# A change to a kernel

A Trainium2 kernel in Tile for eight cores. Each change is traced through the code before it is run; then its result is given, and at the end why.

## The inputs

From the reference program:

~~~python
kernel_name = 'mk_hybrid_d1_jaxref_r8_0cd0e3'
~~~

The reference program's inputs, by name, type and shape, before any split over the cores:

~~~text
L0_attn_a_x: bfloat16 [4, 512, 128]
L0_attn_a_proj_w: bfloat16 [2, 128, 512]
L0_attn_a_proj_b: bfloat16 [2, 512]
L0_attn_a_reto_w: bfloat16 [2, 128, 128]
L0_attn_a_reto_b: bfloat16 [2, 128]
L0_attn_a_ln1_g: bfloat16 [2, 128]
L0_attn_a_ln1_b: bfloat16 [2, 128]
L0_attn_a_ln2_g: bfloat16 [2, 128]
L0_attn_a_ln2_b: bfloat16 [2, 128]
L0_attn_a_ffn1_w: bfloat16 [2, 128, 512]
L0_attn_a_ffn1_b: bfloat16 [2, 512]
L0_attn_a_ffn2_w: bfloat16 [2, 512, 128]
L0_attn_a_ffn2_b: bfloat16 [2, 128]
L0_attn_a_lnf_g: bfloat16 [128]
L0_attn_a_lnf_b: bfloat16 [128]
L0_attn_b_Wq: bfloat16 [16, 128, 8]
L0_attn_b_Wk: bfloat16 [16, 128, 8]
L0_attn_b_Wv: bfloat16 [16, 128, 8]
L0_attn_b_Wo: bfloat16 [128, 128]
L0_attn_b_bo: bfloat16 [128]
L0_ffn_gate_w: bfloat16 [128, 8]
L0_ffn_w1: bfloat16 [8, 128, 512]
L0_ffn_w3: bfloat16 [8, 128, 512]
L0_ffn_w2: bfloat16 [8, 512, 128]
~~~

## The kernel

This version passes the check below.

~~~python
from contextlib import ExitStack
import numpy as np
import ml_dtypes
from concourse import mybir
import concourse.bass as bass
AF = mybir.ActivationFunctionType
ALU = mybir.AluOpType
AX = mybir.AxisListType
F32 = mybir.dt.float32
BF = mybir.dt.bfloat16
HF = mybir.dt.float16
NEG = -1e30
EPS = 1e-5
def input_shard_spec():
    return {"L0_attn_a_x": (("core_a", "core_b"), None, None)}
def _tables():
    gamma = np.float32(1.0) - np.float32(2.0) ** (-5.0 - np.arange(16, dtype=np.float32))
    g = np.repeat(gamma.astype(np.float64), 8)
    hd = np.arange(128)
    r = np.arange(128)
    var = ((hd[:, None] % 32) // 8 == np.arange(4)[None, :]).astype(np.float64)
    block = (hd[:, None] // 8 == hd[None, :] // 8).astype(np.float64)
    ident = np.eye(128)
    tri = (r[None, :] >= r[:, None]).astype(np.float64)
    onesexp = np.broadcast_to((np.arange(32)[None, :] // 8 == np.arange(4)[:, None]).astype(np.float64).reshape(1, 128), (128, 128))
    causal_n = np.where(r[None, :] <= r[:, None], 0.0, NEG)
    cb = np.concatenate([onesexp, ident, causal_n, causal_n.T], axis=1)
    tq = g[:, None] ** r[None, :]
    tk = (g[:, None] ** -r[None, :].astype(float))[:, None, :] * var[:, :, None]
    tkl = g[None, :] ** (128.0 - r[:, None])
    ch = np.concatenate([ident, tq, tk.reshape(128, 512), tkl, tri, block], axis=1)
    pf, ck = [], []
    for half in (0, 1):
        one = np.ones(128)
        co = np.stack([one * half, g**128, one if half == 0 else g**256, one * half], 1)
        ck.append((tkl[:, None, :] * co.T[None, :, :]).reshape(128, 512))
        aug = np.zeros((128, 5))
        aug[9::32, 0] = -60000.0
        aug[10::32, 1] = -60000.0
        aug[8::32, 2:5] = 1.0
        aug[9::32, 3] = 60000.0 * (half == 0)
        aug[10::32, 4] = 60000.0 * (half == 0)
        pf.append(np.concatenate([co, aug], axis=1))
    return cb.astype(ml_dtypes.bfloat16), ch.astype(np.float16), np.stack(pf).astype(np.float32), np.stack(ck).astype(np.float16)
def kernel(tc, ins, outs):
    nc = tc.nc
    V, S, T, G, SP = nc.vector, nc.scalar, nc.tensor, nc.gpsimd, nc.sync
    out = outs[0]
    I = {k.replace("L0_attn_a_", "a_").replace("L0_attn_b_", "b_").replace("L0_ffn_", "f_"): v for k, v in ins.items()}
    cb_np, ch_np, pf_np, ck_np = _tables()
    cb_d, ch_d, pf_d = nc.inline_tensor(cb_np, "cb"), nc.inline_tensor(ch_np, "ch"), nc.inline_tensor(pf_np, "pf")
    ck_d = nc.inline_tensor(ck_np, "ck")
    pid = nc.partition_id()
    half = pid % 2
    peer = (pid // 2) * 2 + (1 - half)
    groups = [list(range(8))]
    with (
        tc.sbuf_pool(name="const", bufs=1) as cp,
        tc.sbuf_pool(name="work", bufs=2) as wp,
    ):
        P = {}
        def pools(nbig, nsm, nacc, fp=True, np1=0):
            es = ExitStack()
            if nbig:
                P["big"] = es.enter_context(tc.psum_pool(name="pbig", bufs=nbig))
            if np1:
                P["p1"] = es.enter_context(tc.psum_pool(name="pp1", bufs=np1))
            P["sm"] = es.enter_context(tc.psum_pool(name="psm", bufs=nsm))
            if nacc:
                P["acc"] = es.enter_context(tc.psum_pool(name="pacc", bufs=nacc))
            P["fp"] = None
            if fp:
                pr = es.enter_context(tc.psum_pool(name="pres", bufs=1))
                P["res"] = pr.tile([128, 512], F32, name="res", tag="res")[:, 0:256]
            return es
        def big():
            return P["big"].tile([128, 1024], F32, name="big", tag="big")
        def small(dt=F32, pool="sm"):
            return P[pool].tile([128, 512], dt, name="sm", tag=pool)
        def smallb():
            return small(BF)
        def smallh():
            return small(HF)
        es = pools(2, 3, 0)
        def load(shape, dt, src, name, eng=SP):
            t = cp.tile(shape, dt, name=name)
            eng.dma_start(out=t[:], in_=src)
            return t
        brow = cp.tile([128, 2, 512], BF, name="brow")
        b1r = cp.tile([128, 2, 512], BF, name="b1r")
        V.memset(brow[:], 0.0)
        V.memset(b1r[:], 0.0)
        x0 = cp.tile([128, 4, 128], BF, name="x0")
        xd = I["a_x"][0].rearrange("(c p) d -> p c d", p=128)
        offs = [half, 1 - half, half + 2, 3 - half]
        SP.dma_start(out=x0[:, 0:2, :], in_=xd[:, 0:2, :])
        S.dma_start(out=x0[:, 2:4, :], in_=xd[:, 2:4, :])
        S.preload_act_table(AF.Gelu)
        ch0 = load([128, 256], HF, ch_d[:, 0:256], "ch0")
        ch = load([128, ch_np.shape[1] - 256], HF, ch_d[:, 256:], "cht")
        vec = cp.tile([12, 128], BF, name="vec")
        S.dma_start(out=vec[0:2, :], in_=I["a_ln1_g"][:, :])
        S.dma_start(out=vec[2:4, :], in_=I["a_ln1_b"][:, :])
        G.dma_start(out=vec[4:12, :], in_=I["a_proj_b"][:, :].rearrange("l (c d) -> (l c) d", c=4))
        pw = cp.tile([128, 2, 512], BF, name="pw")
        SP.dma_start(out=pw[:, 0, :], in_=I["a_proj_w"][0])
        SP.dma_start(out=brow[0:1], in_=I["a_proj_b"][:, :].unsqueeze(0))
        ck = load([128, 512], HF, ck_d[bass.ds(half, 1), :, :].rearrange("o p f -> p (o f)"), "ckt")
        pf = load([128, pf_np.shape[2]], F32, pf_d[bass.ds(half, 1), :, :].rearrange("o p f -> p (o f)"), "pft")
        rw = load([128, 2, 128], BF, I["a_reto_w"][:, :, :].rearrange("l d f -> d l f"), "rw")
        rows = cp.tile([128, 2, 128], BF, name="rows")
        rrow = load([1, 2, 128], BF, I["a_reto_b"][:, :].unsqueeze(0), "rrow")
        rr0 = load([128, 128], BF, I["a_reto_b"][0].unsqueeze(0).broadcast_to([128, 128]), "rr0")
        vec2 = cp.tile([4, 128], BF, name="vec2")
        SP.dma_start(out=vec2[0:2, :], in_=I["a_ln2_g"][:, :])
        SP.dma_start(out=vec2[2:4, :], in_=I["a_ln2_b"][:, :])
        SP.dma_start(out=b1r[0:1], in_=I["a_ffn1_b"][:, :].unsqueeze(0))
        f1 = cp.tile([128, 2, 512], BF, name="f1")
        SP.dma_start(out=f1[:, 0, :], in_=I["a_ffn1_w"][0])
        f2 = cp.tile([128, 2, 4, 128], BF, name="f2")
        SP.dma_start(out=f2[:, 0], in_=I["a_ffn2_w"][0].rearrange("(p c) d -> p c d", c=4))
        frow = load([1, 2, 128], BF, I["a_ffn2_b"][:, :].unsqueeze(0), "frow")
        SP.dma_start(out=pw[:, 1, :], in_=I["a_proj_w"][1])
        SP.dma_start(out=f1[:, 1, :], in_=I["a_ffn1_w"][1])
        SP.dma_start(out=f2[:, 1], in_=I["a_ffn2_w"][1].rearrange("(p c) d -> p c d", c=4))
        SP.dma_start(out=rows[:, 0, :], in_=I["a_lnf_g"][:].unsqueeze(0).broadcast_to([128, 128]))
        SP.dma_start(out=rows[:, 1, :], in_=I["a_lnf_b"][:].unsqueeze(0).broadcast_to([128, 128]))
        lnf = rows
        gwb = load([128, 8], BF, I["f_gate_w"][:, :], "gwb")
        cb = load(list(cb_np.shape), BF, cb_d[:, :], "cbt")
        w1 = load([128, 8, 512], BF, I["f_w1"][:, :, :].rearrange("e d f -> d e f"), "w1")
        w3 = load([128, 8, 512], BF, I["f_w3"][:, :, :].rearrange("e d f -> d e f"), "w3")
        w2 = load([128, 8, 4, 128], BF, I["f_w2"][:, :, :].rearrange("e (p c) d -> p e c d", c=4), "w2")
        wqkv = cp.tile([128, 3, 16, 8], BF, name="wqkv")
        for k, nm in enumerate(("b_Wq", "b_Wk", "b_Wv")):
            SP.dma_start(out=wqkv[:, k, :, :], in_=I[nm][:, :, :].rearrange("h d k -> d h k"))
        wo = load([128, 128], BF, I["b_Wo"][:, :], "wo")
        bo = load([128, 128], BF, I["b_bo"][:].unsqueeze(0).broadcast_to([128, 128]), "bo")
        onesexp = cb[:, 0:128].rearrange("p (i c) -> p i c", i=4)
        identb, mN, mT = cb[:, 128:256], cb[:, 256:384], cb[:, 384:512]
        ident, tq = ch0[:, 0:128], ch0[:, 128:256]
        tk = ch[:, 0:512].rearrange("p (i n) -> p i n", i=4)
        tkl, tri, block = ch[:, 512:640], ch[:, 640:768], ch[:, 768:896]
        co = lambda c: pf[:, c:c + 1]
        aug = lambda c: pf[:, 4 + c:5 + c]
        def fill(n):
            p = small()
            for _ in range(n):
                T.matmul(p[:, 0:256], lhsT=ident, rhs=ch0[:], start=True, stop=True)
        def table(func, dep):
            tt = wp.tile([128, 1], F32, name="tbl", tag="tbl")
            S.activation(tt[:], dep, func, scale=0.0)
        id32 = cp.tile([128, 128], F32, name="id32")
        ones = cp.tile([128, 256], HF, name="ones")
        G.memset(ones[:], 0.0)
        G.memset(ones[0:1, :], 1.0)
        mhalf = cp.tile([128, 4], F32, name="mhalf")
        G.memset(mhalf[:], -0.5)
        vT = cp.tile([128, 16], F32, name="vT")
        hb = cp.tile([128, 2], F32, name="hb")
        vxr = cp.tile([128, 2, 2, 544], HF, name="vxr")
        V.memset(vxr[:, 0], 0.0)
        sink = cp.tile([128, 4], F32, name="sink")
        sinka = cp.tile([128, 8], F32, name="sinka")
        for o in offs:
            V.memset(sink[:, bass.ds(o, 1)], 0.0)
        S.copy(sinka[:, bass.ds(peer, 1)], ones[:, 0:1])
        sinkp = cp.tile([128, 4], F32, name="sinkp")
        for o in offs[::2]:
            G.memset(sinkp[:, bass.ds(o, 1)], 0.0)
        vxa = cp.tile([128, 4, 544], HF, name="vxa")
        nmx = cp.tile([128, 2, 4, 128], HF, name="nmx")
        wx = cp.tile([128, 2, 4, 128], BF, name="wx")
        def diag(v):
            return v.rearrange("p (i x) -> p i x", x=136)[:, :, 0:128].rearrange("p i (j c) -> p i j c", c=32)[:, :, :, 0:8]
        def heads(v):
            return v.rearrange("p (j i d) -> p i j d", i=4, d=8)
        ET = mybir.EngineType
        def stats(x, n, tag, sel=None):
            st = wp.tile([128, n, 6], F32, name="st" + tag, tag="st")
            mv = wp.tile([128, n, 2], F32, name="mv" + tag, tag="mv")
            for t in range(n):
                V.bn_stats(st[:, t, :], x[:, t, :])
            for t in range(n):
                V.bn_aggr(mv[:, t, :], st[:, t, :] if sel is None else sel(st, t))
            return mv
        def rsqrt(mv, n, tag, mul=None, add=EPS):
            ve = wp.tile([128, n], F32, name="ve" + tag, tag="ve")
            if mul is None:
                V.tensor_scalar(ve[:], mv, add, None, ALU.add)
            else:
                V.tensor_scalar(ve[:], mv, mul, add, ALU.mult, ALU.add)
            rs = wp.tile([128, n], F32, name="rs" + tag, tag="rs")
            G.tensor_tensor(rs[:], ve[:], mhalf[:, 0:n], ALU.pow)
            return rs
        def center(x, mv, rs, n, tag, fine=False, sel=lambda x, t: x[:, t, :], then=None):
            xc = wp.tile([128, n, 128], HF, name="xc" + tag, tag="xc%d" % n)
            dg = wp.tile([128, n, 128], HF, name="dg" + tag, tag="dg%d" % n)
            for t in range(n):
                V.tensor_scalar(xc[:, t, :], sel(x, t), mv[:, t, 0:1], None, ALU.subtract)
            if fine:
                xl = wp.tile([128, n, 128], HF, name="xl" + tag, tag="xl%d" % n)
                for t in range(n):
                    V.scalar_tensor_tensor(xl[:, t, :], x[:, t, :], mv[:, t, 0:1], xc[:, t, :], ALU.subtract, ALU.subtract)
            if then:
                then()
            ps = [small(), small()]
            for t in range(n):
                d = ps[t % 2][:, t // 2 * 128:t // 2 * 128 + 128]
                V.tensor_scalar(dg[:, t, :], ident, rs[:, t:t + 1], None, ALU.mult)
                T.matmul(d, lhsT=xc[:, t, :], rhs=dg[:, t, :], start=True, stop=not fine)
                if fine:
                    T.matmul(d, lhsT=xl[:, t, :], rhs=dg[:, t, :], start=False, stop=True)
            return ps
        def ln_T(x, n, tag, fine=False):
            mv = stats(x, n, tag)
            return center(x, mv, rsqrt(mv[:, :, 1], n, tag), n, tag, fine)
        def bias_row(r):
            T.matmul(P["res"][:], lhsT=ones[0:1, 0:128], rhs=r.unsqueeze(1).broadcast_to([1, 2, 128]), start=False, stop=False, skip_group_check=True)
        def two(p):
            return p[:, 0:256].rearrange("p (t c) -> p t c", t=2)
        def affine(dst, ps, g_, b_):
            V.tensor_scalar(dst[0], ps[0], g_, b_, ALU.mult, ALU.add)
            S.activation(dst[1], ps[1], AF.Identity, bias=b_, scale=g_)
        xs = cp.tile([128, 2, 128], F32, name="xs")
        ubuf = cp.tile([128, 2, 128], HF, name="ubuf")
        uall = cp.tile([128, 8, 256], HF, name="uall")
        def retention(l, src):
            nt = 4 if l == 0 else 2
            own = [0, 2] if l == 0 else [0, 1]
            pbias = lambda c: vT[:, 4 + 4 * l + c:5 + 4 * l + c]
            xr = wp.tile([128, 2, 128], F32, name="xr", tag="xr")
            xT = wp.tile([128, nt, 128], HF, name="xT%d" % l)
            kvs = [0, 1, 3] if l == 0 else [0, 1]
            kvw = 256 if l == 0 else 512
            def kvbias():
                ks = [big()] + ([small()] if l == 0 else [])
                for u in range(len(kvs)):
                    T.matmul(kvp(ks, u)[:, 0:256], lhsT=ones[:, 0:128], rhs=brow[:, l, 128:384], start=(l == 1 or u % 2 == 0), stop=False, skip_group_check=True)
                if l == 0:
                    T.matmul(ks[1][:, 384:512], lhsT=ones[:, 0:128], rhs=brow[:, l, 256:384], start=False, stop=False, skip_group_check=True)
                return ks
            def kvp(ks, u):
                if l == 1:
                    return ks[0][:, u * 512:u * 512 + 256]
                return ks[u // 2][:, u % 2 * 256:u % 2 * 256 + 256]
            if l == 0:
                sel = lambda x, t: x[:, bass.ds(offs[t], 1), :].rearrange("p o f -> p (o f)")
                def vecs():
                    vt = small()
                    T.matmul(vt[:, 0:12], lhsT=vec[:], rhs=ident[0:12, 0:12], start=True, stop=True)
                    S.copy(vT[:, 0:12], vt[:, 0:12])
                    S.copy(id32[:], ident)
                    S.mul(hb[:], vT[:, 4:12].rearrange("p (l c) -> p l c", l=2)[:, :, 3], 0.5)
                mv = stats(x0, 4, "0", sel)
                rs00 = rsqrt(mv[:, :, 1], 4, "00", 1.0 + EPS, EPS * EPS)
                fill(8)
                ps = center(x0, mv, rs00, 4, "0", sel=sel, then=vecs)
                pk = kvbias()
                rs = rsqrt(mv[:, 0::2, 1], 2, "01")
                affine([xT[:, 0::2, :], xT[:, 1::2, :]], [two(p) for p in ps], vT[:, l:l + 1], vT[:, 2 + l:3 + l])
                for t in range(2):
                    G.tensor_copy(xs[:, t, :], sel(x0, 2 * t))
                for t in range(2):
                    G.tensor_scalar(xr[:, t, :], xs[:, t, :], mv[:, 2 * t, 0:1], rs[:, t:t + 1], ALU.subtract, ALU.mult)
                G.tensor_tensor(xr[:], xr[:], rr0[:].unsqueeze(1).broadcast_to([128, 2, 128]), ALU.add)
            else:
                pk = kvbias()
                fill(7)
                ps = ln_T(src, 2, "a1")
                fill(3)
                affine([xT[:, 0, :], xT[:, 1, :]], [p[:, 0:128] for p in ps], vT[:, l:l + 1], vT[:, 2 + l:3 + l])
            xo_ap = xT[:, 0::2, :] if l == 0 else xT[:]
            kn = wp.tile([128, 4, 128], HF, name="kn", tag="kn")
            vn = wp.tile([128, 3, 128], HF, name="vn", tag="vn")
            vx = vxr[:, l]
            qk = small()
            kx = wp.tile([128, 4, 2, 128], HF, name="kx")
            qT = wp.tile([128, 2, 128], HF, name="qT")
            scT = wp.tile([128, 2, 4, 4, 128], HF, name="scT")
            xob = wp.tile([128, 256], HF, name="xob")
            th = wp.tile([128, 256], HF, name="th")
            gt = wp.tile([128, 256], HF, name="gt")
            sR = wp.tile([128, 4, 128], HF, name="sR", tag="sR")
            res = P["res"]
            def kxe(t):
                V.scalar_tensor_tensor(kx[:, :, t, :], qk[:, 256 + t * 128:384 + t * 128].unsqueeze(1).broadcast_to([128, 4, 128]), pbias(1), tk, ALU.add, ALU.mult)
            def qeva():
                V.scalar_tensor_tensor(qT[:], two(qk), pbias(0), tq.unsqueeze(1).broadcast_to([128, 2, 128]), ALU.add, ALU.mult)
            def kv(u):
                return kvp(pk, u)[:, 0:128]
            def vv(u):
                return kvp(pk, u)[:, 128:256]
            def kvmm():
                for u, t in enumerate(kvs):
                    T.matmul(kvp(pk, u), lhsT=xT[:, t, :], rhs=pw[:, l, 128:384], start=False, stop=True, skip_group_check=True)
                if l == 0:
                    T.matmul(vv(3), lhsT=xT[:, 2, :], rhs=pw[:, l, 256:384], start=False, stop=True, skip_group_check=True)
            def score(t, jp):
                p = big()
                for i in range(4):
                    for j in (2 * jp, 2 * jp + 1):
                        T.matmul(p[:, j % 2 * 512 + i * 128: j % 2 * 512 + (i + 1) * 128], lhsT=kx[32 * j:32 * j + 32, i, t, :], rhs=qT[32 * j:32 * j + 32, t, :], start=True, stop=True)
                return scT[:, t, 2 * jp:2 * jp + 2].rearrange("p j i n -> p (j i) n"), p[:].rearrange("p (a n) -> p a n", n=128), jp
            def mask(a):
                d, sp, which = a
                if which == 0:
                    V.tensor_tensor(d, sp, tri.unsqueeze(1).broadcast_to([128, 8, 128]), ALU.mult)
                else:
                    for h in (slice(0, 4), slice(4, 8)):
                        S.copy(d[:, h], sp[:, h])
                        G.affine_select(out=d[:, h], in_=d[:, h], pattern=[[0, 4], [1, 128]], compare_op=ALU.is_ge, fill=0.0, base=0, channel_multiplier=-1)
            def gmm():
                pxo = small()
                T.matmul(pxo[:, 0:256], lhsT=pw[:, l, 384:512], rhs=xo_ap, start=True, stop=True)
                return pxo
            def gate(pxo):
                S.activation(xob[:], pxo[:, 0:256], AF.Identity, bias=pbias(3))
                S.activation(th[:], pxo[:, 0:256], AF.Tanh, bias=hb[:, l:l + 1], scale=0.5)
            def resid(t):
                T.matmul(res[:, t * 128:(t + 1) * 128], lhsT=id32[:], rhs=xr[:, t, :], start=(t == 0), stop=False, skip_group_check=True)
            def av(t, jp):
                for i in range(4):
                    for j in jp:
                        T.matmul(ret[32 * j:32 * j + 32, t * 128:(t + 1) * 128], lhsT=vx[:, t, 128 * i + 32 * j:128 * i + 32 * j + 32], rhs=scT[:, t, j, i, :], start=(t == 0 and i == 0), stop=False, skip_group_check=True, tile_position=(0, 32 * j))
            def inter(R, t):
                T.matmul(ret[:, t * 128:(t + 1) * 128], lhsT=R, rhs=qT[:, t, :], start=False, stop=False, skip_group_check=True)
            def gated():
                V.scalar_tensor_tensor(gt[:], th[:], 1.0, xob[:], ALU.add, ALU.mult)
            if l == 0:
                T.matmul(qk[:, 256:512], lhsT=pw[:, l, 128:256], rhs=xo_ap, start=True, stop=True)
                T.matmul(qk[:, 0:256], lhsT=pw[:, l, 0:128], rhs=xo_ap, start=True, stop=True)
                kvmm()
                kxe(0)
                for u in range(2):
                    S.copy(vn[:, u, :], vv(u))
                S.copy(diag(vx[:, 0]), heads(vv(0)))
                qeva()
                V.tensor_tensor(kn[:, 3, :], kv(2), ck[:, 384:512], ALU.mult)
                S.copy(vn[:, 2, :], vv(2))
                S.copy(diag(vx[:, 1]), heads(vv(3)))
                m = score(0, 1)
                pxo = gmm()
                mask(m)
                for c, u in enumerate((1, 0, 1)):
                    V.tensor_tensor(kn[:, c, :], kv(u), ck[:, c * 128:(c + 1) * 128], ALU.mult)
                m = score(0, 0)
                kxe(1)
                gate(pxo)
                pu = small()
                T.matmul(pu[:, 0:128], lhsT=kn[:, 0, :], rhs=vn[:, 1, :], start=True, stop=True)
                for c, u in ((1, 0), (2, 1), (3, 2)):
                    T.matmul(pu[:, 128:256], lhsT=kn[:, c, :], rhs=vn[:, u, :], start=(c == 1), stop=(c == 3))
                mask(m)
                m1 = score(1, 1)
                mask(m1)
                resid(0)
                m2 = score(1, 0)
                resid(1)
                V.tensor_tensor(sR[:, 0:2], two(pu), block.unsqueeze(1).broadcast_to([128, 2, 128]), ALU.mult)
                mask(m2)
                gated()
                vt = small()
                T.matmul(vt[:, 0:4], lhsT=vec2[:], rhs=ident[0:4, 0:4], start=True, stop=True)
                S.copy(vT[:, 12:16], vt[:, 0:4])
                ret = small()
                av(0, range(4))
                for t in range(2):
                    inter(sR[:, t], t)
                av(1, (2, 3))
                av(1, (0, 1))
            else:
                T.matmul(qk[:, 256:512], lhsT=pw[:, l, 128:256], rhs=xo_ap, start=True, stop=True)
                T.matmul(qk[:, 0:256], lhsT=pw[:, l, 0:128], rhs=xo_ap, start=True, stop=True)
                kvmm()
                kxe(0)
                qeva()
                for u in (0, 1):
                    S.copy(vn[:, u, :], vv(u))
                for u in range(2):
                    S.copy(diag(vx[:, u]), heads(vv(u)))
                for u in range(2):
                    V.tensor_tensor(kn[:, u, :], kv(u), tkl, ALU.mult)
                pxo = gmm()
                fill(2)
                m = score(0, 1)
                pu = small()
                for u in range(2):
                    T.matmul(pu[:, u * 128:(u + 1) * 128], lhsT=kn[:, u, :], rhs=vn[:, u, :], start=True, stop=True)
                kxe(1)
                V.tensor_tensor(ubuf[:], two(pu), block.unsqueeze(1).broadcast_to([128, 2, 128]), ALU.mult)
                with tc.collective(replica_groups=groups, shared_outs=[uall[:]], sems=1, stream="u") as cc:
                    (recv,) = cc.sems
                    n = cc.remote_dma_broadcast_einops(uall[:], ubuf[:].rearrange("p t c -> p (t c)"), remote_sem=recv, repeat="R p f -> S p R f")
                    cc.wait_inc(recv, n, acquire=[uall[:]])
                gate(pxo)
                mask(m)
                m = score(0, 0)
                mask(m)
                fill(3)
                m1 = score(1, 1)
                mask(m1)
                m2 = score(1, 0)
                gated()
                mask(m2)
                S.activation(sR[:, 1], ubuf[:, 0], AF.Copy, scale=co(1))
                for c, u in ((0, 0), (2, 0), (3, 1)):
                    S.activation(sR[:, c], uall[:, bass.ds(peer, 1), u * 128:(u + 1) * 128].rearrange("p o f -> p (o f)"), AF.Copy, scale=co(c))
                bias_row(rrow[:, l, :])
                ret = small()
                av(0, range(4))
                inter(sR[:, 1], 1)
                fill(2)
                av(1, (2, 3))
                av(1, (0, 1))
                for c in (0, 2, 3):
                    inter(sR[:, c], min(c, 1))
            gd = wp.tile([128, 256], HF, name="gd")
            for t in range(2):
                c = slice(t * 128, (t + 1) * 128)
                V.scalar_tensor_tensor(gd[:, c], ret[:, c], 0.5, gt[:, c], ALU.mult, ALU.mult)
                T.matmul(res[:, c], lhsT=gd[:, c], rhs=rw[:, l, :], start=False, stop=True, skip_group_check=True)
            return two(res)
        def ffn(l, src):
            res = P["res"]
            ph = [big(), big()]
            b1v = b1r[:, l, :].rearrange("p (q c) -> p c q", c=4)
            for c in range(4):
                T.matmul(ph[c // 2][:, c % 2 * 256:c % 2 * 256 + 256], lhsT=b1v[:, c, :], rhs=ones[:], start=(c % 2 == 0), stop=False, skip_group_check=True)
            fill(5)
            ps = ln_T(src, 2, "f%d" % l)
            fill(3)
            if l == 1:
                for k in range(2):
                    for i in range(4):
                        G.tensor_copy(wx[:, k, i].rearrange("p (j c) -> p j c", j=4)[:, :, 0:8], wqkv[:, k].rearrange("p (j i) d -> p i j d", i=4)[:, i])
            xT2 = wp.tile([128, 256], HF, name="xT2")
            affine([xT2[:, 0:128], xT2[:, 128:256]], [p[:, 0:128] for p in ps], vT[:, 12 + l:13 + l], vT[:, 14 + l:15 + l])
            hh = wp.tile([128, 4, 256], HF, name="hh")
            f1v = f1[:, l, :].rearrange("p (q c) -> p c q", c=4)
            for h in range(2):
                for c in (2 * h, 2 * h + 1):
                    T.matmul(ph[h][:, c % 2 * 256:c % 2 * 256 + 256], lhsT=f1v[:, c, :], rhs=xT2[:], start=False, stop=True, skip_group_check=True)
                S.activation(hh[:, 2 * h:2 * h + 2, :], ph[h][:, 0:512].rearrange("p (c n) -> p c n", c=2), AF.Gelu)
            bias_row(frow[:, l, :])
            for c in range(4):
                for t in range(2):
                    T.matmul(res[:, t * 128:(t + 1) * 128], lhsT=hh[:, c, t * 128:(t + 1) * 128], rhs=f2[:, l, c, :], start=False, stop=(c == 3), skip_group_check=True)
            if l == 0:
                V.memset(vxr[:, 1], 0.0)
                V.memset(wx[:], 0.0)
                V.memset(nmx[:], 0.0)
            else:
                V.memset(vxa[:], 0.0)
            return two(res)
        x0b = cp.tile([128, 2, 128], F32, name="x0b")
        x1 = cp.tile([128, 2, 128], F32, name="x1")
        with tc.manual_schedule(engines={ET.PE, ET.DVE, ET.Activation, ET.Pool}):
            xp = None
            for l in range(2):
                xp = retention(l, xp)
                xp = ffn(l, xp)
            G.tensor_tensor(x0b[:], xs[:], lnf[:, 1:2, :].broadcast_to([128, 2, 128]), ALU.add)
            table(AF.Silu, vT[:, 0:1])
            fill(10)
            mv = stats(xp, 2, "lf")
            rs = rsqrt(mv[:, :, 1], 2, "lf")
            xhf = wp.tile([128, 2, 128], F32, name="xhf")
            for t in range(2):
                V.scalar_tensor_tensor(xhf[:, t, :], xp[:, t, :], mv[:, t, 0:1], lnf[:, 0, :], ALU.subtract, ALU.mult)
            for t in range(2):
                V.scalar_tensor_tensor(x1[:, t, :], xhf[:, t, :], rs[:, t:t + 1], x0b[:, t, :], ALU.mult, ALU.add)
        es.close()
        def moe(x, xin, odt, nm, pre=None):
            fill(7 if pre else 14)
            mv, rs = pre if pre else (None, None)
            if pre is None:
                mv = stats(xin, 2, nm)
                rs = rsqrt(mv[:, :, 1], 2, nm)
            ps = center(xin, mv, rs, 2, nm, True)
            xT = wp.tile([128, 256], HF, name="xTm")
            V.tensor_copy(xT[:, 0:128], ps[0][:, 0:128])
            S.copy(xT[:, 128:256], ps[1][:, 0:128])
            bank = [None]
            def up(e, w):
                p = big()
                wv = w[:, e, :].rearrange("p (q c) -> p c q", c=4)
                for c in range(4):
                    T.matmul(p[:, c * 256:(c + 1) * 256], lhsT=wv[:, c, :], rhs=xT[:], start=True, stop=True)
                return p
            sil = wp.tile([128, 8, 1024], HF, name="sil", bufs=1)
            hs = wp.tile([128, 8, 4, 256], HF, name="hs", bufs=1)
            xa = wp.tile([128, 2, 128], F32, name="xa", tag="xa")
            xo = cp.tile([128, 2, 128], odt, name="xo" + nm)
            def silu(e):
                a = up(e, w1)
                S.activation(sil[:, e, :], a[:], AF.Silu)
            def prod(e):
                b = up(e, w3)
                h = hs[:, e].rearrange("p c n -> p (c n)")
                for c in ((slice(0, 512), slice(512, 1024)) if e == 7 else (slice(0, 1024),)):
                    V.tensor_tensor(h[:, c], b[:, c], sil[:, e, c], ALU.mult)
            def down(e):
                y = small() if e < 7 else big()
                w = 128 if e < 7 else 512
                for cs in ((0, 1), (2, 3)):
                    for t in range(2):
                        for c in cs:
                            T.matmul(y[:, t * w:t * w + 128], lhsT=hs[:, e, c, t * 128:(t + 1) * 128], rhs=w2[:, e, c, :], start=(c == 0 and (t == 0 or e == 7)), stop=(c == 3), skip_group_check=True)
                if e < 6:
                    yg = wp.tile([128, 2, 128], F32, name="yg", tag="yg", bufs=3)
                    for t in range(2):
                        S.activation(yg[:, t, :], y[:, t * 128:(t + 1) * 128], AF.Copy, scale=gate[:, t, e:e + 1])
                    for t in ((slice(0, 1), slice(1, 2)) if e == 5 else (slice(0, 2),)):
                        G.tensor_tensor(xa[:, t], (x if e == 0 else xa)[:, t], yg[:, t], ALU.add)
                else:
                    for t in range(2):
                        V.scalar_tensor_tensor((xo if e == 7 else xa)[:, t, :], y[:, t * w:t * w + 128], gate[:, t, e:e + 1], xa[:, t, :], ALU.mult, ALU.add)
            silu(0)
            silu(1)
            xTl = wp.tile([128, 256], HF, name="xTl")
            for t in range(2):
                V.tensor_tensor(xTl[:, t * 128:(t + 1) * 128], ps[t][:, 0:128], xT[:, t * 128:(t + 1) * 128], ALU.subtract)
            pl = small()
            for t in range(2):
                T.matmul(pl[:, t * 8:(t + 1) * 8], lhsT=xT[:, t * 128:(t + 1) * 128], rhs=gwb[:], start=True, stop=False)
                T.matmul(pl[:, t * 8:(t + 1) * 8], lhsT=xTl[:, t * 128:(t + 1) * 128], rhs=gwb[:], start=False, stop=True)
            lg = wp.tile([128, 2, 8], F32, name="lg")
            V.tensor_copy(lg[:], pl[:, 0:16].rearrange("p (t e) -> p t e", t=2))
            mx = wp.tile([128, 2, 8], F32, name="mx")
            for t in range(2):
                V.max(out=mx[:, t, :], in_=lg[:, t, :])
            sm = wp.tile([128, 2], F32, name="smid")
            G.tensor_tensor(sm[:], mx[:, :, 0], mx[:, :, 1], ALU.add)
            df = wp.tile([128, 2, 8], F32, name="df")
            ge = wp.tile([128, 2, 8], F32, name="ge")
            for t in range(2):
                G.tensor_scalar(df[:, t, :], lg[:, t, :], 2.0, sm[:, t:t + 1], ALU.mult, ALU.subtract)
            for t in range(2):
                G.tensor_scalar(ge[:, t, :], lg[:, t, :], mx[:, t, 1:2], 0.5, ALU.is_ge, ALU.mult)
            prod(0)
            silu(2)
            tg = wp.tile([128, 2, 8], F32, name="tg")
            S.activation(tg[:], df[:], AF.Tanh, scale=0.5)
            gate = wp.tile([128, 2, 8], F32, name="gate")
            G.tensor_tensor(tg[:], tg[:], ge[:], ALU.mult)
            G.tensor_tensor(gate[:], tg[:], ge[:], ALU.add)
            for e in range(1, 6):
                prod(e)
                silu(e + 2)
                if e < 5:
                    down(e - 1)
            if nm == "m0":
                table(AF.Exp, sil[:, 7, 0:1])
            prod(6)
            down(4)
            prod(7)
            for e in (5, 6, 7):
                down(e)
            return xo
        es = pools(3, 2, 0, False)
        with tc.manual_schedule(engines={ET.PE, ET.DVE, ET.Activation, ET.Pool}):
            x2 = moe(x1, x1, F32, "m0")
        qx = cp.tile([128, 4, 2, 128], HF, name="qx")
        qx2 = cp.tile([128, 4, 2, 128], HF, name="qx2")
        kx = cp.tile([128, 4, 4, 128], HF, name="kxb")
        x2b = cp.tile([128, 2, 128], F32, name="x2b")
        woT = cp.tile([128, 128], BF, name="woT")
        xTo = cp.tile([128, 2, 128], HF, name="xTo")
        xalls = []
        with tc.manual_schedule(engines={ET.PE, ET.DVE, ET.Activation, ET.Pool}):
            fill(18)
            ps = ln_T(x2, 2, "at")
            V.tensor_copy(xTo[:, 0, :], ps[0][:, 0:128])
            S.copy(xTo[:, 1, :], ps[1][:, 0:128])
            for t in range(2):
                xa_ = cp.tile([128, 8, 128], HF, name="xall%d" % t)
                with tc.collective(replica_groups=groups, shared_outs=[xa_[:]], sems=1, stream="x%d" % t) as cc:
                    (recv,) = cc.sems
                    n = cc.remote_dma_broadcast_einops(xa_[:], xTo[:, t, :], remote_sem=recv, repeat="R p f -> S p R f")
                    cc.wait_inc(recv, n, acquire=[xa_[:]])
                xalls.append(xa_)
            G.tensor_tensor(x2b[:], x2[:], bo[:].unsqueeze(1).broadcast_to([128, 2, 128]), ALU.add)
        es.close()
        es = pools(0, 4, 1, False, 3)
        xpeer = lambda t: xalls[t][:, bass.ds(peer, 1), :].rearrange("p o f -> p (o f)")
        nd = small(pool="acc")
        def warm(n):
            for _ in range(n):
                T.matmul(nd[:, 0:256], lhsT=ident, rhs=ch0[:], start=True, stop=True, skip_group_check=True)
        def proj(w, ip):
            p = small()
            for ii in range(2):
                T.matmul(p[:, ii * 256:(ii + 1) * 256], lhsT=wx[:, w, 2 * ip + ii], rhs=xTo[:], start=True, stop=True)
            return p[:].rearrange("p (i t n) -> p i t n", i=2, t=2)
        def kpeer(t):
            p = small()
            for i in range(4):
                T.matmul(p[:, i * 128:(i + 1) * 128], lhsT=wx[:, 1, i], rhs=xpeer(t), start=True, stop=True)
            return p[:].rearrange("p (i n) -> p i n", i=4)
        def vproj(src, t, o):
            pv = small()
            T.matmul(pv[:, 0:128], lhsT=src, rhs=wqkv[:, 2].rearrange("p h k -> p (h k)"), start=True, stop=True)
            return lambda f: f(diag(vxa[:, 2 * t + o]), heads(pv[:, 0:128]))
        first = [True] * 4
        grp = [(0, (0, 1)), (0, (2, 3))] + [(1, (i,)) for i in range(4)]
        rc = wp.tile([128, 256], F32, name="rc")
        ao = wp.tile([128, 256], HF, name="ao")
        pTs = {}
        def p1mm(g, jp):
            t, il = grp[g]
            nb = 2 + 2 * t
            W = nb * 128
            ps = [small(pool="p1") for _ in range(2)]
            ops = []
            for ii, i in enumerate(il):
                for jj in range(2):
                    j = 2 * jp + jj
                    ops.append(lambda ii=ii, jj=jj, j=j, i=i: T.matmul(ps[jj][:, ii * W:(ii + 1) * W], lhsT=qx[32 * j:32 * j + 32, i, t, :], rhs=kx[32 * j:32 * j + 32, i, 0:nb, :], start=(ii == 0), stop=False, skip_group_check=True))
            def fin():
                for jj in range(2):
                    for ii in range(len(il)):
                        o = (ii + 1) * W
                        T.matmul(ps[jj][:, o - 256:o - 128], lhsT=identb, rhs=mN, start=False, stop=True, skip_group_check=True)
                    V.tensor_reduce(nmx[:, t, il[0]:il[-1] + 1, 32 * (2 * jp + jj) + 8], ps[jj][:].rearrange("p (i n) -> p i n", n=W), AX.X, ALU.max, negate=True)
            return ops, fin
        def q2(g):
            t, il = grp[g]
            pq = small()
            for ii, i in enumerate(il):
                T.matmul(pq[:, ii * 128:(ii + 1) * 128], lhsT=wx[:, 0, i], rhs=xTo[:, t, :], start=True, stop=False)
                T.matmul(pq[:, ii * 128:(ii + 1) * 128], lhsT=nmx[:, t, i, :], rhs=ident, start=False, stop=True)
            d, p = qx2[:, il[0]:il[-1] + 1, t, :], pq[:, 0:128 * len(il)].rearrange("p (i n) -> p i n", n=128)
            if g == 5:
                V.tensor_scalar(d, p, aug(t), None, ALU.add)
            else:
                S.activation(d, p, AF.Identity, bias=aug(t))
        def p2mm(g, jp):
            t, il = grp[g]
            nb = 2 + 2 * t
            W = nb * 128
            if g not in pTs:
                pTs[g] = wp.tile([128, 4, len(il), W], HF, name="pT%d" % t, tag="pT", bufs=3)
            pT = pTs[g]
            pss = [small() for _ in range(2)]
            ops = [lambda: T.matmul(pss[0][:, 0:256], lhsT=identb, rhs=cb[:, 128:384], start=True, stop=True, skip_group_check=True)] * (1 if g == 4 else 2 if 0 < 2 * g + jp < 3 else 0)
            for ii, i in enumerate(il):
                for b in range(nb):
                    for jj in range(2):
                        j = 2 * jp + jj
                        o = ii * W + b * 128
                        ops.append(lambda o=o, j=j, i=i, b=b, ii=ii, jj=jj: T.matmul(pss[jj][:, o:o + 128], lhsT=kx[32 * j:32 * j + 32, i, b, :], rhs=qx2[32 * j:32 * j + 32, i, t, :], start=(ii == 0 and b == 0), stop=False, skip_group_check=True))
            def fin():
                for jj in range(2):
                    for ii in range(len(il)):
                        o = (ii + 1) * W
                        T.matmul(pss[jj][:, o - 256:o - 128], lhsT=identb, rhs=mT, start=False, stop=True, skip_group_check=True)
                    S.activation(pT[:, 2 * jp + jj], pss[jj][:].rearrange("p (i n) -> p i n", n=W), AF.Exp, scale=float(1.0 / np.sqrt(8.0)))
            return ops, fin
        def both(a, b):
            (o1, f1_), (o2, f2_) = a, b
            n = max(len(o1), len(o2)) // 2
            for k in range(n):
                for o in (o2, o1):
                    for f in o[2 * k:2 * k + 2]:
                        f()
            f2_()
            f1_()
        def one(a):
            for f in a[0]:
                f()
            a[1]()
        def av(g, part, kinds=(0, 1)):
            t, il = grp[g]
            pT = pTs[g]
            nb = 2 + 2 * t
            order = [b for b in range(nb) if b != nb - 2] + [nb - 2]
            for b in order[part * nb // 2:(part + 1) * nb // 2]:
                for ii, i in enumerate(il):
                    for j in range(4 if 0 in kinds else 0):
                        T.matmul(nd[32 * j:32 * j + 32, t * 128:(t + 1) * 128], lhsT=vxa[:, b, 128 * i + 32 * j:128 * i + 32 * j + 32], rhs=pT[:, j, ii, b * 128:(b + 1) * 128], start=first[j], stop=False, skip_group_check=True, tile_position=(0, 32 * j))
                        first[j] = False
                    for j in range(4 if 1 in kinds else 0):
                        T.matmul(nd[32 * j:32 * j + 32, 256 + t * 128:256 + (t + 1) * 128], lhsT=onesexp[:, i, :], rhs=pT[:, j, ii, b * 128:(b + 1) * 128], start=False, stop=False, skip_group_check=True, tile_position=(0, 32 * j))
        def norm(t):
            c = slice(t * 128, (t + 1) * 128)
            V.reciprocal(rc[:, c], nd[:, 256 + t * 128:384 + t * 128])
            V.tensor_tensor(ao[:, c], nd[:, c], rc[:, c], ALU.mult)
        with tc.manual_schedule(engines={ET.PE, ET.DVE, ET.Activation}):
            pq, pk = [], []
            for ip in range(2):
                pq.append(proj(0, ip))
                pk.append(proj(1, ip))
            def kown(ip):
                S.activation(kx[:, 2 * ip:2 * ip + 2, 0::2, :], pk[ip], AF.Identity, bias=aug(2))
            kown(0)
            for ip in range(2):
                for t in range(2):
                    V.tensor_scalar(qx[:, 2 * ip:2 * ip + 2, t, :], pq[ip][:, :, t, :], aug(t), None, ALU.add)
            warm(2)
            p = kpeer(0)
            S.activation(kx[:, 0:2, 1, :], p[:, 0:2], AF.Identity, bias=aug(3))
            kown(1)
            V.tensor_scalar(kx[:, 2:4, 1, :], p[:, 2:4], aug(3), None, ALU.add)
            warm(4)
            one(p1mm(0, 0))
            p = kpeer(1)
            warm(2)
            S.activation(kx[:, :, 3, :], p, AF.Identity, bias=aug(4))
            one(p1mm(0, 1))
            pwo = small()
            T.matmul(pwo[:, 0:128], lhsT=wo[:], rhs=ident, start=True, stop=True)
            for t in range(2):
                vproj(xTo[:, t, :], t, 0)(S.copy)
            S.copy(woT[:], pwo[:, 0:128])
            one(p1mm(1, 1))
            q2(0)
            for t in range(2):
                vproj(xpeer(t), t, 1)(S.copy)
            one(p1mm(1, 0))
            for g in range(4):
                if g == 0:
                    one(p2mm(g, 0))
                    one(p1mm(g + 2, 1))
                else:
                    both(p2mm(g, 0), p1mm(g + 2, 1))
                q2(g + 1)
                if g > 0:
                    av(g - 1, 0)
                both(p2mm(g, 1), p1mm(g + 2, 0))
                if g > 0:
                    av(g - 1, 1)
            one(p2mm(4, 0))
            q2(5)
            norm(0)
            one(p2mm(4, 1))
            one(p2mm(5, 0))
            av(3, 0)
            av(3, 1)
            one(p2mm(5, 1))
            av(4, 0)
            av(4, 1)
            table(AF.Silu, pTs[5][:, 3, 0, 0:1])
            po = small()
            spare = small(pool="p1")
            def wo_(c):
                for s_ in range(2):
                    T.matmul(po[64 * c:64 * c + 64, s_ * 128:(s_ + 1) * 128], lhsT=ao[:, c * 128 + s_:c * 128 + 128:2], rhs=woT[:], start=False, stop=True, skip_group_check=True, tile_position=(0, 64 * c))
            for s_ in range(2):
                for c in range(2):
                    T.matmul(po[64 * c:64 * c + 64, s_ * 128:(s_ + 1) * 128], lhsT=id32[:, s_::2], rhs=x2b[:, c, :], start=(s_ == 0), stop=False, skip_group_check=True, tile_position=(0, 64 * c))
            for k in (1, 0):
                av(5, 0, (k,))
                av(5, 1, (k,))
            wo_(0)
            norm(1)
            for _ in range(6):
                T.matmul(spare[:, 0:256], lhsT=ident, rhs=ch0[:], start=True, stop=True)
            wo_(1)
            x3 = cp.tile([128, 2, 128], F32, name="x3")
            for _ in range(8):
                T.matmul(spare[:, 0:256], lhsT=ident, rhs=ch0[:], start=True, stop=True)
            mv3 = stats(two(po), 2, "m1")
            for t in range(2):
                S.copy(x3[:, t, :], po[:, t * 128:(t + 1) * 128])
            rs3 = rsqrt(mv3[:, :, 1], 2, "m1")
        es.close()
        es = pools(3, 2, 0, False)
        with tc.manual_schedule(engines={ET.PE, ET.DVE, ET.Activation, ET.Pool}):
            x4 = moe(x3, x3, BF, "m1", (mv3, rs3))
        od = out[:, :, :].rearrange("b (c q s) d -> q b c (s d)", q=64, s=2)
        oall = cp.tile([128, 8, 256], BF, name="oall")
        for a in range(2):
            pa_ = slice(64 * a, 64 * a + 64)
            with tc.collective(replica_groups=groups, shared_outs=[oall[pa_]], sems=1, stream="o%d" % a) as cc:
                (recv,) = cc.sems
                n = cc.remote_dma_broadcast_einops(oall[pa_], x4[pa_].rearrange("p s d -> p (s d)"), remote_sem=recv, repeat="R p f -> S p R f")
                cc.wait_inc(recv, n, acquire=[oall[pa_]])
            ov = oall[pa_].rearrange("p (b h) f -> p b h f", h=2)
            for h in range(2):
                ((SP, G), (S, G))[a][h].dma_start(out=od[:, :, 2 * a + h, :], in_=ov[:, :, h, :])
        es.close()
~~~

## The check

Each version is built for the chip and then run in the instruction-level simulator with its race detector on. The run must end, and the outputs must be finite and agree with the reference within bounds. A version can fail by a data race, a semaphore race, a deadlock, NaN or inf, wrong values, a read of memory that it has not written, or a refusal by the build. The simulator fills memory that was never written with NaN and refuses most reads of bytes that still belong to an earlier tile. Tile gives a tile its slot at its first write; tiles of one tag take their slots in the order in which the code first writes them, while other ready work may be reordered; a deadlock over slots is found when the kernel is built.

## Change 1, to the kernel above

~~~diff
--- before.py
+++ after.py
@@ -643,7 +643,7 @@
                 pTs[g] = wp.tile([128, 4, len(il), W], HF, name="pT%d" % t, tag="pT", bufs=3)
             pT = pTs[g]
             pss = [small() for _ in range(2)]
-            ops = [lambda: T.matmul(pss[0][:, 0:256], lhsT=identb, rhs=cb[:, 128:384], start=True, stop=True, skip_group_check=True)] * (1 if g == 4 else 2 if 0 < 2 * g + jp < 3 else 0)
+            ops = [lambda: T.matmul(pss[0][:, 0:256], lhsT=identb, rhs=cb[:, 128:384], start=True, stop=True, skip_group_check=True)] * ((1, 3, 3, 2)[2 * g + jp] if g < 2 else 1 if g == 4 else 0)
             for ii, i in enumerate(il):
                 for b in range(nb):
                     for jj in range(2):
@@ -659,7 +659,7 @@
             return ops, fin
         def both(a, b):
             (o1, f1_), (o2, f2_) = a, b
-            n = max(len(o1), len(o2)) // 2
+            n = (max(len(o1), len(o2)) + 1) // 2
             for k in range(n):
                 for o in (o2, o1):
                     for f in o[2 * k:2 * k + 2]:
@@ -705,7 +705,7 @@
             warm(4)
             one(p1mm(0, 0))
             p = kpeer(1)
-            warm(2)
+            warm(4)
             S.activation(kx[:, :, 3, :], p, AF.Identity, bias=aug(4))
             one(p1mm(0, 1))
             pwo = small()
@@ -713,6 +713,7 @@
             for t in range(2):
                 vproj(xTo[:, t, :], t, 0)(S.copy)
             S.copy(woT[:], pwo[:, 0:128])
+            warm(3)
             one(p1mm(1, 1))
             q2(0)
             for t in range(2):
~~~

### Trace

1. The hunks, in order.
 - Hunk 1: the count of dummy matmuls at the head of `ops` in `p2mm` changes; they write `pss[0][:, 0:256]` (pool tag `sm`).
 - Hunk 2: the trip count `n` in `both` is rounded up.
 - Hunk 3: `warm(2)` after `kpeer(1)` becomes `warm(4)`, writing `nd[:, 0:256]` (pool `acc`).
 - Hunk 4: a new `warm(3)` after the `woT` copy writes the same `nd` columns.

2. Counts. The expression is `(1, 3, 3, 2)[2 * g + jp] if g < 2 else 1 if g == 4 else 0`. For g=0 the index is 0 or 1, giving 1 and 3. For g=1 it is 2 or 3, giving 3 and 2. From g=2 on the tuple is not indexed; g=4 gives 1, the others 0. No index passes 3.

3. Does `both` still issue every op? The loop issues `o[2 * k:2 * k + 2]` for k below n.
 - `p2mm(0, 1)`: two i, nb=2, two jj give 8 real ops, plus 3 is 11. `p1mm(2, 0)` has 2. n=(11+1)//2=6; the slices reach index 12, so op 10 is issued at k=5.
 - `p2mm(1, 0)`: 11 again, n=6.
 - `p2mm(1, 1)`: 8+2=10, n=11//2=5, slices up to 10.
 - g=2 and g=3: one i, nb=4, two jj give 8, n=9//2=4, complete.
 - `p2mm(0, 0)` (9 ops) and g=4 (9 for each jp) go through `one`, which walks the whole list.
 With the old floor, 11 ops would have lost the last score matmul; hunk 2 is what saves it. Slices past the end of the shorter list are empty.

4. Can a dummy's result leak into the scores? The dummies stand first in `ops`, and both callers keep list order. The first real op for jj=0 has o=0 and `start=(ii == 0 and b == 0)`, hence True. The Trainium skill's PSUM page says such a matmul clears the written bits of the whole 2 KiB bank over the quadrants it writes; its output spans 128 partitions, so all four are cleared. Columns 0:128 are overwritten at once. Columns 128:256, left holding mask values by the dummy, have clear bits, so the b=1 matmul overwrites them; for ii=1 the columns 256:512 behave likewise. `fin` then adds `mT` to finished scores. For `pss[1]` nothing changes.

5. Are two TensorE writes of different row tiles now loose on one bank? The dummy uses all 128 rows and is followed in `pss[0]` by a 32-row tile, at row 0 for jp=0 and row 64 for jp=1. That tile's rows lie inside those the dummy occupies, so they are not disjoint tiles running side by side. jj=1 goes to `pss[1]`, another bank, and interleaved p1 ops go to pool `p1`. No pairing of separate row tiles on one bank arises from the added dummies.

6. Slots. The dummy makes the first write of `pss[0]`, and `pss[1]` comes after, the same order as without it. In `p2mm(0, 0)` the slot must be freed by earlier readers: the `vproj` copies, the `woT` copy and the `q2(0)` activation, all issued before. A PE wait there depends only on ACT or DVE work that precedes it in the code. Extra dummies in `p2mm(0, 1)` wait on earlier Exp or copy reads, also already issued. No cycle follows, and no new tile is created.

7. Do the added `warm` calls damage `nd`? All come before the loop `for g in range(4)`, and the first `av` is `av(g - 1, 0)` at g=1, so no real partial sum exists yet. `warm` sets bits on columns 0:256 of all quadrants. In `av(0, 0)`, each j first writes with `start=first[j]` True on quadrant j, clearing that bank's bits there. The denominators at columns 256:384 follow with `start=False` on clear bits, and t=1 columns 128:256, stale from `warm`, also have clear bits and are overwritten at first. Nothing but PE touches `nd` until `norm(0)`.

8. Operands. `ident` and `ch0[:]` are fp16 in SBUF, loaded at the start; `identb` and `cb[:, 128:384]` are bf16 with 256 columns, loaded by the `cbt` DMA. Each output is 256 fp32, inside one bank. `warm` does not read the `kpeer(1)` result, so placing more of it before the `kx[:, :, 3, :]` activation only spends PE time.

9. Weighing. No fault was met. The riskiest access is the larger dummy write into `pss[0]` together with the odd list length; the `start` of the first score matmul closes the first, and `(... + 1) // 2` the second. The forecast is that the version passes.

Verdict before the run: it passes the check (chance of passing: 96 in 100).

### Result

The version passed the check.

## Why change 1 passed

A near version read memory that it had not written, or went out of bounds:

~~~text
concourse.bass_interp.WorkerFailure: Worker process crashed during simulation: 1 (exit code 1), 2 (exit code 1), 3 (exit code 1), 4 (exit code 1), 5 (exit code 1), 6 (exit code 1), 7 (exit code 1), 8 (exit code 1)
Worker 1 raised RuntimeError: Attempt to read data for psum tensor sm_1244 (id: 104) accessed memory that's potentially conflicting with
- sm_1212 (line 79, id: 98)
(The other workers' errors are in this exception's `raised`, and on stderr.)
~~~

From that version to this one:

~~~diff
--- before.py
+++ after.py
@@ -660,5 +660,5 @@
         def both(a, b):
             (o1, f1_), (o2, f2_) = a, b
-            n = max(len(o1), len(o2)) // 2
+            n = (max(len(o1), len(o2)) + 1) // 2
             for k in range(n):
                 for o in (o2, o1):
~~~

The riskiest place is the odd list length. `p2mm(0, 1)` and `p2mm(1, 0)` now carry three dummies and eight score matmuls, 11 ops, and `both` issues two per trip. With `n = (max(len(o1), len(o2)) + 1) // 2` there are six trips, so index 10 is issued.

The near version keeps `n = max(len(o1), len(o2)) // 2`, which gives five trips and reaches indices 0 to 9. The op lost is the last score matmul: ii=1, b=1, jj=1, writing `pss[1]` columns 384:512. For ii=1 `fin` adds `mT` only at 256:384, yet the Exp reads `pss[jj][:]` whole. Those columns still hold an earlier `sm` tile, and the near run stops on a read of an `sm` tile that conflicts with another. The message names two `sm` tiles but not the reading line; the Exp after `p2mm(0, 1)`, the first such list, is the likely one.

The deciding rule, that a read of bytes still owned by an earlier tile is refused, is the checker's, shown by the message. In the kernel before the change these lists had two dummies, 10 ops, so the floor lost nothing.

The trace in hindsight. The forecast was right. Step 3 decided it: 11 ops give six trips after rounding up, 10 give five, eight give four, and it says what the floor would have lost. The near run bears that out. Steps 4 and 7 rest on `start=(ii == 0 and b == 0)` and `start=first[j]`, with the PSUM page's account of the cleared bits; recounted, they hold. The result settles the slot doubt of step 6 for the build and the checker. For the row tiles of step 5 it shows only that the simulator raised nothing; that step's reasoning about the chip stays not run.

To carry over. When ops are added to a list that a loop issues in fixed-size slices, recount every list length against the trip count, and see which columns the dropped op alone would have written before a full-tile read.
